# A change to a kernel

A Trainium2 kernel in raw Bass. Each change is traced through the code before it is run; then its result is given, and at the end why.

## The inputs

The reference program's inputs, by name, type and shape:

~~~text
L0_attn_a_hidden_states: float32 [16, 1024, 256]
L0_attn_a_Wq: float32 [256, 256]
L0_attn_a_Wk: float32 [256, 256]
L0_attn_a_Wv: float32 [256, 256]
L0_attn_a_Wb: float32 [256, 4]
L0_attn_a_conv_q_w: float32 [256, 4]
L0_attn_a_conv_k_w: float32 [256, 4]
L0_attn_a_conv_v_w: float32 [256, 4]
L0_attn_a_local_w: float32 [256, 7]
L0_attn_a_mid_w: float32 [256, 25]
L0_attn_a_r_w1: float32 [312, 624]
L0_attn_a_r_b1: float32 [624]
L0_attn_a_r_w2: float32 [624, 16]
L0_attn_a_r_b2: float32 [16]
L0_attn_a_mix_w: float32 [4, 64]
L0_attn_a_onorm_w: float32 [64]
L0_attn_a_Wo: float32 [256, 256]
L0_attn_b_w_qkv: float32 [768, 256]
L0_attn_b_w_out: float32 [256, 256]
L0_ffn_slot_init: float32 [64, 256]
L0_ffn_slot_scale: float32 [64, 1]
L0_ffn_w1: float32 [128, 512]
L0_ffn_b1: float32 [128]
L0_ffn_w2: float32 [64, 128]
L0_ffn_b2: float32 [64]
L0_ffn_gru_wih: float32 [768, 256]
L0_ffn_gru_whh: float32 [768, 256]
L0_ffn_gru_bih: float32 [768]
L0_ffn_gru_bhh: float32 [768]
L0_ffn_wv: float32 [256, 256]
L0_ffn_bv: float32 [256]
L0_ffn_wo: float32 [256, 256]
L0_ffn_bo: float32 [256]
L0_ffn_tau: float32 [1]
~~~

## The kernel

This version passes the check below. Parts that the changes do not touch are left out, as marked.

~~~python
from collections import namedtuple
from contextlib import ExitStack
import numpy as np
import concourse.bass as bass
from concourse import mybir
ALU = mybir.AluOpType
ACT = mybir.ActivationFunctionType
AX = mybir.AxisListType
F32 = mybir.dt.float32
BF16 = mybir.dt.bfloat16
P = 128
SEQS, L, D = 16, 1024, 256
T = L // P
HALVES = D // P
BANK = 512
NB = L // BANK
H, DH = 4, 64
MID, LOCAL = 25, 7
SHIFTS, CG = 4, 32
GROUPS = D // CG
MID_STEPS, LOCAL_STEPS = -(-MID // SHIFTS), -(-LOCAL // SHIFTS)
PAD = SHIFTS * (MID_STEPS - 1)
# ... lines 23 to 25 left out
HC = -(-HID // P)
HLAST = HID - (HC - 1) * P
FLOOR = 0.01
EPS = 1e-5
SLOTS, FH, TOPK = 64, 128, 8
# ... lines 31 to 34 left out
CHUNK = 32
BLOCKS = P // CHUNK
def chain_of(eng, sem):
    count = [0]
    def settle(ins):
        count[0] += 1
        ins.then_inc(sem, 1)
        eng.wait_ge(sem, count[0])
    return settle
def bc(ap, n):
    return ap.unsqueeze(len(ap.shape)).to_broadcast(list(ap.shape) + [n])
def named(kind, **things):
# ... lines 47 to 54 stand in the diff
    first = nums[0]
    for here, after in zip(nums, nums[1:] + [None]):
        if after != here + 1:
            nc.sync.sem_clear(range(first, here + 1))
            first = after
def setup(nc, w, k, ps, s, ones_rows):
    with ExitStack() as tmp:
        def sb(name, shape, dt=F32):
            return tmp.enter_context(nc.sbuf_tensor(name, shape, dt))
# ... lines 64 to 86 left out
        with nc.Block() as block:
            @block.sync
            def _(sp):
# ... lines 90 to 122 left out
                for dst, src in loads:
                    dst = dst if isinstance(dst, bass.AP) else dst[:]
                    sp.dma_start(dst, src, allow_slow_non_contiguous=True).then_inc(s.loaded, 16)
# ... lines 126 to 131 left out
            def _(pool):
                nc.gpsimd.memset(mean64[:], 1.0 / SLOTS).then_inc(s.const, 1)
                nc.gpsimd.memset(k.mhalf[:], -0.5).then_inc(s.const, 1)
                nc.gpsimd.memset(k.xn[:, :, D:D + 1], 1.0).then_inc(s.const, 1)
                pool.wait_ge(s.const, 2)
                pool.wait_ge(s.mix_square, 1)
                nc.gpsimd.tensor_tensor(mixv[:, 1, :], mixv[:, 0, :], k.mhalf[:, 0:HALVES], ALU.pow).then_inc(s.mix_square, 1)
                nc.gpsimd.memset(ones[:], 1.0).then_inc(s.const, 1)
# ... lines 140 to 210 left out
def norm_statistics(nc, k, s, settle, x, u):
    pair = slice(2 * u, 2 * u + 2)
    for t in (2 * u, 2 * u + 1):
        last = nc.vector.bn_stats(k.stats[:, t, :], x[:, t, :])
    settle(last)
    for t in (2 * u, 2 * u + 1):
        last = nc.vector.bn_aggr(k.mv[:, t, :], k.stats[:, t, :])
    settle(last)
    nc.vector.tensor_scalar(k.negm[:, pair], k.mv[:, pair, 0], -1.0, None, ALU.mult).then_inc(s.var, 1)
    nc.vector.tensor_scalar(k.vare[:, pair], k.mv[:, pair, 1], EPS, None, ALU.add).then_inc(s.var, 1)
def inverse_deviations(nc, k, s, pool):
    for u in range(T // 2):
        pair = slice(2 * u, 2 * u + 2)
        pool.wait_ge(s.var, 2 * (u + 1))
        nc.gpsimd.tensor_tensor(k.rstd[:, pair], k.vare[:, pair], k.mhalf[:, 0:2], ALU.pow).then_inc(s.rstd, 1)
        pool.wait_ge(s.rstd, 2 * u + 1)
        nc.gpsimd.tensor_tensor(k.shift[:, pair], k.rstd[:, pair], k.negm[:, pair], ALU.mult).then_inc(s.rstd, 1)
# ... lines 228 to 234 left out
def add_with_statistics(nc, k, s, dve, settle, out, base=None):
# ... lines 236 to 240 left out
def keep_warm(nc, k, scratch, n):
    for _ in range(n):
        nc.tensor.matmul(scratch, k.identb[:, 0:P], k.identb[:], start=True, stop=True)
# ... lines 244 to 250 left out
def turn_normed_act(nc, k, ps, s, act):
    for n in range(NB):
        act.wait_ge(s.xn_turned, HALVES * n + 1)
        nc.scalar.activation(k.xnT[:, 0, n * BANK:(n + 1) * BANK], ps[:, 4 + HALVES * n, :], ACT.Copy).then_inc(s.xn0, 1)
def turn_normed_dve(nc, k, ps, s, dve):
    for n in range(NB):
        dve.wait_ge(s.xn_turned, HALVES * n + 2)
        nc.vector.tensor_copy(k.xnT[:, 1, n * BANK:(n + 1) * BANK], ps[:, 4 + HALVES * n + 1, :]).then_inc(s.xn1, 1)
def first_norm(nc, k, ps, s, io):
    with nc.Block() as block:
        @block.scalar
        def _(act):
            for t in range(T):
                act.wait_ge(s.rstd, 2 * (t // 2 + 1))
                normalise_tile(nc, k, k.x0, t).then_inc(s.next_normed, 1)
            turn_normed_act(nc, k, ps, s, act)
        @block.vector
        def _(dve):
            settle = chain_of(dve, s.dve)
            dve.wait_ge(io.loaded, 16)
            for u in range(T // 2):
                norm_statistics(nc, k, s, settle, k.x0, u)
            turn_normed_dve(nc, k, ps, s, dve)
        @block.gpsimd
        def _(pool):
            inverse_deviations(nc, k, s, pool)
        @block.tensor
        def _(pe):
            pe.wait_ge(s.next_normed, T)
            turn_normed_pe(nc, k, ps, s)
    clear(nc, s)
def early_features(m):
    return m.prob[:].rearrange("p n c -> p (n c)").rearrange("p (t f h) -> p t f h", t=T, h=H)
def substitution_tensors(m):
# ... lines 285 to 292 stand in the diff
        rows, solved = slice(j + 1, CHUNK), slice(0, j + 1)
        shape = [P, CHUNK - 1 - j, j + 1]
        settle(nc.vector.tensor_tensor(product[:, rows, solved], X[:, j:j + 1, solved].to_broadcast(shape),
                                       block_a[:, rows, j:j + 1].to_broadcast(shape), ALU.mult))
        last = nc.vector.tensor_tensor(X[:, rows, solved], X[:, rows, solved], product[:, rows, solved], ALU.add)
# ... lines 298 to 313 stand in the diff
            nc.gpsimd.memset(pre[:, :, :, 0:3], 0.0).then_inc(s.padded, 1)
# ... lines 315 to 347 stand in the diff
                for u in range(T // 2):
                    if i == 1:
                        pe.wait_ge(s.tm, u + 1)
                    for j in range(2):
                        for a in range(HALVES):
# ... lines 353 to 366 stand in the diff
                        u = (i * HALVES + a) * NB + n
                        if u >= 4:
                            pe.wait_ge(s.pre, u - 3)
                        for c in range(HALVES):
# ... lines 371 to 407 stand in the diff
                        act.wait_ge(s.proj, u + 1)
                        if i == 2:
                            act.wait_ge(s.conv, a + 1)
                        nc.scalar.activation(pre[:, i % 2, a, 3 + n * BANK:3 + (n + 1) * BANK], ps[:, u % 4, :],
                                             ACT.Copy).then_inc(s.pre, 1)
# ... lines 413 to 461 stand in the diff
                        ins = nc.vector.scalar_tensor_tensor(acc[:, a, :], src[:, j:j + L], k.cw[:, tap, a, j:j + 1],
                                                             acc[:, a, :], ALU.mult, ALU.add)
                        if j < 3:
                            settle(ins)
# ... lines 466 to 594 stand in the diff
    C, HALF = CHUNK, 2 * CHUNK
    B0, B1, B2, B3 = (slice(C * b, C * (b + 1)) for b in range(BLOCKS))
    TOP, LOW = slice(0, HALF), slice(HALF, P)
    KSU, O, ST, KQ, AT_T, L5, L6 = 0, 1, 2, (3, 4), 5, 6, 7
    with ExitStack() as tmp:
        def sb(name, shape):
            return tmp.enter_context(nc.sbuf_tensor(name, shape, F32))
# ... lines 602 to 611 left out
        def bank(b, n, first=0):
# ... lines 613 to 621 left out
        steps = [[step - lag for lag in LAGS] for step in range(T + LAGS[-1])]
        with nc.Block() as block:
            @block.gpsimd
            def _(pool):
                nc.gpsimd.memset(AT5[:], 0.0).then_inc(s.zeroed, 1)
                nc.gpsimd.memset(Z[:], 0.0).then_inc(s.zeroed, 1)
                nc.gpsimd.memset(S[:], 0.0).then_inc(s.zeroed, 1)
                for t0, _, _, _, _, t in steps:
                    if t0 < T:
                        if t0 >= 2:
                            pool.wait_ge(s.summed, t0 - 1)
                        for n, (i, j) in enumerate(((0, 1), (0, 2), (1, 2))):
                            nc.gpsimd.tensor_tensor(squares[:, t0 % 2, 1 + n, :], paths[i][:, t0, :], paths[j][:, t0, :],
                                                    ALU.mult).then_inc(s.products, 1)
                    if t >= 0:
# ... lines 637 to 639 left out
                        for n in range(3):
                            nc.gpsimd.tensor_tensor(with_delta[:, t % 2, 1 + n, :], m.delta_tm[:, t, :], paths[n][:, t, :],
                                                    ALU.mult).then_inc(s.d_products, 1)
            @block.tensor
            def _(pe):
                for t0, t1, t2, t3, t4, t in steps:
                    if t == -1:
                        keep_warm(nc, k, ps[:, O, :], 10)
                    if t >= 0:
# ... lines 649 to 651 left out
                        for h in range(H):
                            rows = slice(DH * (h % 2), DH * (h % 2) + DH)
# ... lines 654 to 691 left out
                    if t >= 0:
                        pe.wait_ge(s.r, t + 1)
                        pe.wait_ge(s.t6, t + 1)
                        for h in range(H):
                            last = nc.tensor.matmul(ps[:, KSU, D + h * DH:D + (h + 1) * DH], TT[:, t, h * P:(h + 1) * P],
                                                    r[:, b, h * DH:(h + 1) * DH], start=False, stop=True,
                                                    skip_group_check=True)
# ... lines 699 to 711 left out
                    if t >= 0:
                        pe.wait_ge(s.u, t + 1)
                        if t < T - 1:
                            for a in range(HALVES):
                                last = nc.tensor.matmul(ps[:, ST, a * P:(a + 1) * P], m.k_tm[:, t, a * P:(a + 1) * P],
                                                        u[:, b, a * P:(a + 1) * P], start=(t == 0 and a == 0), stop=False,
                                                        skip_group_check=True)
                            last.then_inc(s.s_ps, 1)
                        pe.wait_ge(s.attn, 2 * (t + 1))
                        for h in range(H):
                            last = nc.tensor.matmul(ps[:, O, h * DH:(h + 1) * DH], attnT[:, b, h * P:(h + 1) * P],
                                                    u[:, b, h * DH:(h + 1) * DH], start=False, stop=True,
                                                    skip_group_check=True)
# ... lines 725 to 844 left out
def route(nc, k, m, ps, s):
    with ExitStack() as tmp:
        def sb(name, shape):
            return tmp.enter_context(nc.sbuf_tensor(name, shape, F32))
# ... lines 849 to 948 left out
def mix_and_project(nc, k, m, ps, s):
    with ExitStack() as tmp:
        def sb(name, shape):
            return tmp.enter_context(nc.sbuf_tensor(name, shape, F32))
# ... lines 953 to 960 left out
        SUMS = 6
# ... lines 962 to 967 left out
            def _(pool):
                for n in range(NB):
                    cols = slice(n * GN, (n + 1) * GN)
                    pool.wait_ge(s.scale_in, n + 1)
                    nc.gpsimd.tensor_tensor(scale[:, cols], ms[:, cols], k.mhalf[:, 0:GN], ALU.pow).then_inc(s.scale, 1)
                inverse_deviations(nc, k, s, pool)
# ... lines 974 to 992 left out
            def _(act):
                for n in range(NB):
                    for a in range(HALVES):
                        act.wait_ge(s.mixed, HALVES * n + a + 1)
                        nc.scalar.activation(sqT[:, a, half(n)], ps[:, HALVES * n + a, :], ACT.Square,
                                             scale=k.mixc[:, a:a + 1]).then_inc(s.square, 1)
                    for a in range(HALVES):
                        nc.scalar.activation(mT[:, a, half(n)], ps[:, HALVES * n + a, :], ACT.Copy).then_inc(s.kept, 1)
                for n in range(NB):
                    act.wait_ge(s.scale, n + 1)
                    nc.scalar.activation(of(wide, n), bc(scale[:, n * GN:(n + 1) * GN], DH), ACT.Copy).then_inc(s.wide, 1)
                normalise(nc, k, s, act, k.x1)
# ... lines 1005 to 1056 left out
def slot_ffn(nc, k, ps, s, tag, io=None, store=None, load=None):
    with ExitStack() as tmp:
        def sb(name, shape):
            return tmp.enter_context(nc.sbuf_tensor(name, shape, F32))
        hT = sb(f"{tag}_ht", [FH, L])
        lg = sb(f"{tag}_lg", [P, T, SLOTS])
        left = sb(f"{tag}_left", [P, T, SLOTS])
# ... lines 1064 to 1238 left out
            def _(pool):
                inverse_deviations(nc, k, s, pool)
            if store is not None:
                @block.sync
                def _(sp):
                    sp.dma_start(k.x0[:], load).then_inc(io.loaded, 16)
                    for n in range(NB):
                        half = slice(n * (T // NB), (n + 1) * (T // NB))
                        sp.wait_ge(s.x_out, (n + 1) * (T // 2 // NB))
                        sp.dma_start(store[:, half], k.x1[:, half]).then_inc(io.stored, 16)
# ... lines 1249 to 1253 left out
STEPS = [(n, kt) for n in range(NB) for kt in range((n + 1) * (BANK // P))]
NSTEPS = len(STEPS)
# ... lines 1256 to 1292 left out
def softmax_attention(nc, k, ps, s, stacked, ones_rows):
    with ExitStack() as tmp:
        def sb(name, shape, dt=F32):
            return tmp.enter_context(nc.sbuf_tensor(name, shape, dt))
# ... lines 1297 to 1497 left out
        with nc.Block() as block:
            @block.gpsimd
            def _(pool):
                settle = chain_of(pool, s.pool)
                nc.gpsimd.memset(va[:, :, :, AD:AD + 1], 1.0).then_inc(s.const, 1)
                for u in range(2 * HALVES * NB):
                    i, a, n = unit(u)
                    cols = slice(n * BANK, (n + 1) * BANK)
                    pool.wait_ge(s.second, u + 1)
                    nc.gpsimd.tensor_tensor(parts[i][:, 2, a, cols], rest[:, u, :], parts[i][:, 1, a, cols],
                                            ALU.subtract).then_inc(s.third, 1)
                for h in range(AG * NB):
                    split_max_pool(pool, settle, h)
                inverse_deviations(nc, k, s, pool)
            @block.tensor
            def _(pe):
# ... lines 1514 to 1531 left out
                for gs in range(AG * NSTEPS):
                    first, end = max_ops_before(gs), max_ops_before(gs + 1)
# ... lines 1534 to 1578 left out
            def _(act):
                def part(u, which):
# ... lines 1581 to 1604 left out
            def _(dve):
                settle = chain_of(dve, s.dve)
                turn_normed_dve(nc, k, ps, s, dve)
                for u in range(2 * HALVES * NB):
                    i, a, n = unit(u)
                    dve.wait_ge(s.first, u + 1)
# ... lines 1611 to 1638 left out
            def _(sp):
                def stack(g, which, cols, done):
                    a, low = g // 2, (g % 2) * GH * AD
                    sp.wait_ge((s.first, s.second, s.third)[which], done)
# ... lines 1643 to 1648 left out
                def rows(h):
                    g, n = h // NB, h % NB
                    sp.wait_ge(s.ring_out, turn_use(h) + 1)
                    sp.dma_start(qs[NCOMB * AD:QROWS, g % NBUF, :, n * BANK:(n + 1) * BANK],
                                 mrow[:, h % 2, :]).then_inc((s.m_rows0, s.m_rows1)[n], 16)
# ... lines 1654 to 1664 left out
                for which in range(3):
                    stack(2, which, whole, 8)
                rows(2)
                rows(3)
                sp.wait_ge(s.scores, NSTEPS * GH)
                for which in range(3):
                    stack(3, which, whole, 8)
                for h in range(4, AG * NB):
                    rows(h)
# ... lines 1674 to 1685 stand in the diff
    "mi": "part mixed square kept summed scale_in scale wide spread ot out",
    "ff": "h_ps h logits shifted exp alpha gathered at_ps alphat gi git_ps git gates rz_in rz n_in n mem memt_ps memt "
          "values_ps values out x_out next_normed next_turned next_kept",
    "sa": "const ones first second third rest qk_ps v_ps v_out slot_ready slot_free merged split m_turned m_rows0 m_rows1 scores ring_out "
          "sums o_out osb_turned pool stacked_late out turned ot1",
}
def sequence(nc, k, ps, s, stacked, bounce, ones_rows, store, load):
    with ExitStack() as first:
        def sf(name, shape):
            return first.enter_context(nc.sbuf_tensor(name, shape, F32))
        paths = sf("paths", [P, PATHS, T, D])
        m = named(
            "DeltaTensors",
            kT=sf("kT", [P, HALVES, L]), qT=sf("qT", [P, HALVES, L]),
            paths=paths, local_tm=paths[:, 0], mid_tm=paths[:, 1], v_tm=paths[:, 2], delta_tm=paths[:, 3],
            feats=k.xn[:, :, 0:FEATS],
            k_tm=sf("k_tm", [P, T, D]), ev=k.x1,
            beta=sf("beta", [P, T * H]), ss=sf("ss", [P, 2, T * H]),
            rn=sf("rn", [P, 2, T * H]), negd=sf("negd", [P, T * H]), e=sf("e", [P, T * H]),
            prob=sf("prob", [P, T * H, PATHS]))
        with ExitStack() as inner:
            pre = inner.enter_context(nc.sbuf_tensor("pre", [P, 2, HALVES, 3 + L], F32))
# ... lines 1708 to 1715 stand in the diff
    slot_ffn(nc, k, ps, s["ff"], "ffa")
    softmax_attention(nc, k, ps, s["sa"], stacked, ones_rows)
    slot_ffn(nc, k, ps, s["ff"], "ffb", s["io"], store=store, load=load)
def build(nc, w, y):
    with ExitStack() as ctx:
        def sb(name, shape, dt=F32):
            return ctx.enter_context(nc.sbuf_tensor(name, shape, dt))
        ps = ctx.enter_context(nc.psum_tensor("ps", [P, 8, BANK], F32))
        k = named(
            "Constants",
            wq=sb("wq", [P, HALVES, D]), wk=sb("wk", [P, HALVES, D]), wv=sb("wv", [P, HALVES, D]),
            wb=sb("wb", [P, HALVES, H]), cw=sb("cw", [P, 3, HALVES, 4]),
            stack=sb("stack", [P, (MID_STEPS + LOCAL_STEPS) * GROUPS, CG]),
# ... lines 1729 to 1731 left out
            ident=sb("ident", [P, P]), identb=sb("identb", [P, 4 * P], BF16),
            incl=sb("incl", [P, P]),
            causal=sb("causal", [P, P], BF16), causalT=sb("causalT", [P, P], BF16), ones2=sb("ones2", [P, 2]),
            invtau=sb("invtau", [P, 1]), w1x=sb("w1x", [P, HALVES, FH]), w2T=sb("w2T", [FH, SLOTS]),
            b2=sb("b2", [P, SLOTS]), wihT=sb("wihT", [P, HALVES, 3 * D]), hs=sb("hs", [SLOTS, D]),
            hbias=sb("hbias", [FH, 1]), grz=sb("grz", [SLOTS, 2 * D]), hn=sb("hn", [SLOTS, D]),
            bihn=sb("bihn", [SLOTS, D]), wvo=sb("wvo", [P, HALVES, D]), bvo=sb("bvo", [SLOTS, D]),
            wqkvT=sb("wqkvT", [P, HALVES, 3 * D]), woutT=sb("woutT", [P, HALVES, D]),
            mhalf=sb("mhalf", [P, 2 * T * H]),
# ... lines 1741 to 1751 stand in the diff
        bounce = nc.dram_tensor("bounce", [3, BLOCKS, T * H, CHUNK, CHUNK], F32, kind="Internal").ap()
        with nc.Block() as block:
            @block.sync
            def _(sp):
                sp.dma_start(k.x0[:], next_x_view[SEQS - 1]).then_inc(s["io"].loaded, 16)
                sp.sem_inc(s["io"].stored, 16 * NB)
        first_norm(nc, k, ps, s["ff"], s["io"])
        with nc.Fori(0, SEQS) as b:
            sequence(nc, k, ps, s, stacked, bounce, ones_rows, y_view[b], next_x_view[b])
        with nc.Block() as block:
            @block.sync
            def _(sp):
                sp.wait_ge(s["io"].loaded, 16)
                sp.wait_ge(s["io"].stored, 16 * NB)
def laid_out(inputs):
    def a(name):
        return np.asarray(inputs[name])
    def lags(w, taps, steps):
        padded = np.zeros((D, SHIFTS * steps), w.dtype)
        padded[:, :taps] = w[:, ::-1]
        return padded.reshape(GROUPS, CG, steps, SHIFTS).transpose(3, 1, 2, 0).reshape(P, steps * GROUPS)
    def rows(v, n):
        return np.broadcast_to(v.reshape(1, -1), (n, v.size))
# ... lines 1775 to 1777 left out
    own, ffn = "L0_attn_a_", "L0_ffn_"
# ... lines 1779 to 1814 left out
~~~

## The check

Each version is built for the chip and then run in the instruction-level simulator with its race detector on. The run must end, and the outputs must be finite and agree with the reference within bounds. A version can fail by a data race, a semaphore race, a deadlock, NaN or inf, wrong values, a read of memory that it has not written, or a refusal by the build. The simulator fills memory that was never written with NaN and refuses most reads of bytes that still belong to an earlier tile.

## Change 1, to the kernel above

~~~diff
--- before.py
+++ after.py
@@ -47,8 +47,8 @@
     return namedtuple(kind, things)(**things)
 def by_blocks(ap, n):
     return ap[:].rearrange("p t (h n) -> p (t h) n", n=n)
-def sems(nc, ctx, prefix, names, common=()):
-    own = {n: ctx.enter_context(nc.semaphore(f"{prefix}_{n}")) for n in names.split()}
+def sems(nc, ctx, prefix, names, common=(), lent=()):
+    own = {n: lent[i] if lent else ctx.enter_context(nc.semaphore(f"{prefix}_{n}")) for i, n in enumerate(names.split())}
     return named("Semaphores", **own, **{n: x for n, x in zip(COMMON.split(), common)})
 def clear(nc, s):
     nums = sorted(x.num for x in s)
@@ -285,8 +285,8 @@
     def two_squares(ap):
         flat = ap.rearrange("p t d -> p (t d)").rearrange("p (s i j) -> p s i j", i=CHUNK, j=CHUNK)
         return flat[:, 0], flat[:, 1]
-    return two_squares(m.delta_tm) + two_squares(m.local_tm)
-EARLY_COLUMNS = 6
+    block_a, (X, XT) = two_squares(m.delta_tm)[0], two_squares(m.local_tm)
+    return block_a, XT, X, XT
 def substitute(nc, dve, settle, m, columns):
     block_a, product, X, _ = substitution_tensors(m)
     for j in columns:
@@ -298,16 +298,25 @@
         if j < columns[-1]:
             settle(last)
     return last
-def project_and_convolve(nc, k, m, rep, pre, A, bounce, ps, s, io):
+def project_and_convolve(nc, k, m, rep, pre, A, TT, bounce, ps, s, lc, io):
     def channel_major(ap):
         return ap.rearrange("p t d -> p (t d)").rearrange("p (a l) -> p a l", a=HALVES)
-    vT, acc = channel_major(m.delta_tm), channel_major(m.ev[:])
+    vT = channel_major(m.delta_tm)
+    accs = [channel_major(m.k_tm[:]), channel_major(m.v_tm), channel_major(m.k_tm[:])]
     sq = [channel_major(m.local_tm), channel_major(m.mid_tm)]
     outs = [m.kT, vT, m.qT]
-    AB = 6
+    AB, SUMS = 6, 7
     TAPS = (1, 2, 0)
     GRAM = (4, 0, 2, 4)
     BETA, SS = slice(0, T * H), (slice(2 * T * H, 3 * T * H), slice(4 * T * H, 5 * T * H))
+    Xd = m.delta_tm
+    block_a, product, X, XT = substitution_tensors(m)
+    def out_cm(a, col, n):
+        r, c = 4 * a + col // D, col % D
+        return k.xn[:, r:r + n // D, 0:D] if n >= D else k.xn[:, r, c:c + n]
+    units = [(c, a, n) for c in range(2) for a in range(HALVES) for n in range(NB)]
+    def rows(b):
+        return slice(CHUNK * b, CHUNK * (b + 1))
     with nc.Block() as block:
         @block.gpsimd
         def _(pool):
@@ -315,33 +324,55 @@
             pool.wait_ge(s.padded, 1)
             nc.gpsimd.memset(rep[:, :, 0:PAD + SHIFTS - 1], 0.0).then_inc(s.padded, 1)
             X = substitution_tensors(m)[2]
-            pool.wait_ge(s.sums, 1)
+            pool.wait_ge(s.sums, HALVES)
             nc.gpsimd.memset(X, 0.0).then_inc(s.unit, 1)
             pool.wait_ge(s.unit, 1)
             nc.gpsimd.memset(X.rearrange("p i j -> p (i j)")[:, 0:CHUNK * CHUNK:CHUNK + 1], 1.0).then_inc(s.unit, 1)
+            pool.wait_ge(s.conv, 3 * HALVES)
+            nc.gpsimd.memset(TT, 0.0).then_inc(lc.zeroed, 1)
+            pool.wait_ge(s.ss, 2)
+            nc.gpsimd.tensor_tensor(m.rn[:], m.ss[:], k.mhalf[:].rearrange("p (i n) -> p i n", i=2),
+                                    ALU.pow).then_inc(lc.rnorm, 1)
+            pool.wait_ge(lc.inverse, 1)
+            nc.gpsimd.memset(Xd[:], 0.0).then_inc(lc.zeroed, 1)
         @block.sync
         def _(sp):
+            def copies(a):
+                sp.wait_ge(s.silu, HALVES + a + 1)
+                for sh in range(SHIFTS):
+                    for g in range(P // CG):
+                        sp.dma_start(rep[CG * sh:CG * (sh + 1), a * (P // CG) + g, PAD + sh:PAD + L],
+                                     vT[CG * g:CG * (g + 1), a, 0:L - sh]).then_inc((s.rep0, s.rep1)[a], 16)
             sp.wait_ge(s.padded, 2)
-            sp.wait_ge(s.silu, 2 * HALVES)
-            for sh in range(SHIFTS):
-                for g in range(P // CG):
-                    sp.dma_start(rep[CG * sh:CG * (sh + 1), g::P // CG, PAD + sh:PAD + L],
-                                 vT[CG * g:CG * (g + 1), :, 0:L - sh]).then_inc(s.rep, 16)
+            copies(0)
+            copies(1)
             sp.wait_ge(s.a, T)
             for b in range(BLOCKS):
                 part = slice(CHUNK * b, CHUNK * (b + 1))
                 sp.dma_start(bounce[0, b].rearrange("g r c -> r g c"),
                              by_blocks(A, P)[part, :, part]).then_inc(s.blocks_out, 16)
-            sp.wait_ge(s.rep, 16 * SHIFTS * (P // CG))
+            sp.wait_ge(s.rep0, 16 * SHIFTS * (P // CG))
             sp.wait_ge(s.blocks_out, 16 * BLOCKS)
             block_a = substitution_tensors(m)[0]
             sp.wait_ge(s.turned, T)
-            sp.dma_start(block_a, bounce[0].rearrange("b g r c -> (b g) r c")).then_inc(s.blocks, 16)
+            sp.dma_start(block_a, bounce[0].rearrange("b g r c -> (b g) r c")).then_inc(lc.blocks, 16)
+            sp.wait_ge(lc.inverse, 1)
+            sp.dma_start(bounce[1].rearrange("b g r c -> (b g) r c"), X).then_inc(lc.inverse_out, 16)
+            sp.wait_ge(lc.inverse, 2)
+            sp.dma_start(bounce[2].rearrange("b g r c -> (b g) r c"), XT).then_inc(lc.inverse_out, 16)
+            sp.wait_ge(lc.inverse_out, 32)
+            sp.wait_ge(lc.zeroed, 2)
+            for b in range(BLOCKS):
+                if b < 3:
+                    left = CHUNK * (b % 2)
+                    sp.dma_start(by_blocks(Xd, 2 * CHUNK)[rows(b), :, left:left + CHUNK],
+                                 bounce[1, b].rearrange("g r c -> r g c")).then_inc(lc.inverse_in, 16)
+                sp.dma_start(by_blocks(TT, P)[rows(b), :, rows(b)],
+                             bounce[2, b].rearrange("g r c -> r g c")).then_inc(lc.inverse_in, 16)
+            sp.wait_ge(lc.inverse_in, 16 * (2 * BLOCKS - 1))
         @block.tensor
         def _(pe):
             def to_token_major(i):
-                if i == 0:
-                    keep_warm(nc, k, ps[:, 7, :], 14)
                 pe.wait_ge(s.silu, HALVES * (i + 1))
                 if i == 0:
                     pe.wait_ge(s.a, 6)
@@ -353,14 +384,30 @@
                             last = nc.tensor.transpose(ps[:, u, j * D + a * P:j * D + (a + 1) * P],
                                                        outs[i][:, a, (2 * u + j) * P:(2 * u + j + 1) * P], k.ident[:])
                     last.then_inc(s.turned, 1)
-            def sums_of_squares(i):
-                for a in range(HALVES):
-                    pe.wait_ge(s.squared, HALVES * i + a + 1)
-                    for t in range(T):
-                        first = SS[i].start + t * H + 2 * a
-                        last = nc.tensor.matmul(ps[:, AB, first:first + 2], sq[i][:, a, t * P:(t + 1) * P], k.ones2[:],
-                                                start=False, stop=True, skip_group_check=True)
+            def sums_of_squares(i, a):
+                pe.wait_ge(s.squared, HALVES * i + a + 1)
+                for t in range(T):
+                    first = SS[i].start + t * H + 2 * a
+                    last = nc.tensor.matmul(ps[:, SUMS, first:first + 2], sq[i][:, a, t * P:(t + 1) * P], k.ones2[:],
+                                            start=(i == 0 and a == 0 and t == 0), stop=True, skip_group_check=True)
                 last.then_inc(s.sums, 1)
+            def betas(t):
+                for c in range(HALVES):
+                    last = nc.tensor.matmul(ps[:, AB, t * H:(t + 1) * H], k.xnT[:, c, t * P:(t + 1) * P],
+                                            k.wb[:, c, :], start=(t == 0 and c == 0), stop=(c == HALVES - 1),
+                                            skip_group_check=True)
+                if t == T - 1:
+                    last.then_inc(s.beta, 1)
+            def gram(u):
+                for j in range(2):
+                    t = 2 * u + j
+                    for h in range(H):
+                        part = slice(DH * (h % 2), DH * (h % 2) + DH)
+                        kt = m.kT[part, h // 2, t * P:(t + 1) * P]
+                        col = (2 * j + h // 2) * P
+                        last = nc.tensor.matmul(ps[:, GRAM[u] + h % 2, col:col + P], kt, kt,
+                                                start=(j == 0 and h < 2), stop=True, skip_group_check=True)
+                last.then_inc(s.gram, 1)
             for i, w in enumerate((k.wk, k.wv, k.wq)):
                 for a in range(HALVES):
                     for n in range(NB):
@@ -371,37 +418,59 @@
                             last = nc.tensor.matmul(ps[:, u % 4, :], w[:, c, a * P:(a + 1) * P],
                                                     k.xnT[:, c, n * BANK:(n + 1) * BANK],
                                                     start=(c == 0), stop=(c == HALVES - 1))
-                        last.then_inc(s.proj, 1)
-            for t in range(T):
-                for c in range(HALVES):
-                    last = nc.tensor.matmul(ps[:, AB, t * H:(t + 1) * H], k.xnT[:, c, t * P:(t + 1) * P],
-                                            k.wb[:, c, :], start=(t == 0 and c == 0), stop=(c == HALVES - 1),
-                                            skip_group_check=True)
-            last.then_inc(s.beta, 1)
+                            if c == HALVES - 1:
+                                last.then_inc(s.proj, 1)
+                            if i == 2:
+                                betas(HALVES * (u - 8) + c)
+            pe.wait_ge(s.silu, HALVES)
+            gram(0)
+            pe.wait_ge(s.pre, 3 * HALVES * NB)
+            gram(1)
+            sums_of_squares(0, 0)
+            gram(2)
+            sums_of_squares(0, 1)
             pe.wait_ge(s.tanh, 1)
-            sums_of_squares(0)
-            pe.wait_ge(s.pre, 3 * HALVES * NB)
-            for u in range(T // 2):
-                if u == 3:
-                    pe.wait_ge(s.a, 2)
-                for j in range(2):
-                    t = 2 * u + j
-                    for h in range(H):
-                        part = slice(DH * (h % 2), DH * (h % 2) + DH)
-                        kt = m.kT[part, h // 2, t * P:(t + 1) * P]
-                        col = (2 * j + h // 2) * P
-                        last = nc.tensor.matmul(ps[:, GRAM[u] + h % 2, col:col + P], kt, kt,
-                                                start=(j == 0 and h < 2), stop=True, skip_group_check=True)
-                last.then_inc(s.gram, 1)
+            keep_warm(nc, k, ps[:, AB, :], 6)
+            pe.wait_ge(s.a, 2)
+            gram(3)
+            pe.wait_ge(s.ss, 1)
+            for a in range(HALVES):
+                sums_of_squares(1, a)
             to_token_major(0)
-            keep_warm(nc, k, ps[:, 7, :], 4)
-            pe.wait_ge(s.ss, 1)
-            sums_of_squares(1)
             to_token_major(1)
-            keep_warm(nc, k, ps[:, 7, :], 14)
+            keep_warm(nc, k, ps[:, AB, :], 4)
+            pe.wait_ge(s.padded, 2)
+            pe.wait_ge(s.a, T)
+            pe.wait_ge(s.ss, 2)
+            for u, (c, a, n) in enumerate(units):
+                steps, base = ((MID_STEPS, 0), (LOCAL_STEPS, MID_STEPS))[c]
+                if u in (0, NB):
+                    pe.wait_ge((s.rep0, s.rep1)[a], 16 * SHIFTS * (P // CG))
+                if u >= 4:
+                    pe.wait_ge(lc.evac, u - 3)
+                for j in range(steps):
+                    for g in range(P // CG):
+                        gg = a * (P // CG) + g
+                        last = nc.tensor.matmul(
+                            ps[CG * g:CG * (g + 1), 4 + u % 4, :], k.stack[:, (base + j) * GROUPS + gg, :],
+                            rep[:, gg, PAD + n * BANK - SHIFTS * j:PAD + (n + 1) * BANK - SHIFTS * j],
+                            start=(j == 0), stop=(j == steps - 1))
+                last.then_inc(lc.conv, 1)
+                if u % 4 == 3:
+                    c = u // 4
+                    pe.wait_ge(lc.evac, u + 1)
+                    for v in range(T // 2):
+                        pe.wait_ge(*((lc.tm, v + 1) if c else (s.tm, T)))
+                        for j in range(2):
+                            for aa in range(HALVES):
+                                last = nc.tensor.transpose(
+                                    ps[:, v, j * D + aa * P:j * D + (aa + 1) * P],
+                                    out_cm(aa, (2 * v + j) * P, P), k.ident[:])
+                        last.then_inc(lc.turned, 1)
+            keep_warm(nc, k, ps[:, 4, :], 8)
         @block.scalar
         def _(act):
-            def evacuate(i, halves=range(HALVES)):
+            def evacuate(i, halves):
                 for a in halves:
                     for n in range(NB):
                         u = (i * HALVES + a) * NB + n
@@ -413,49 +482,65 @@
             def silu(i, halves=range(HALVES)):
                 for a in halves:
                     act.wait_ge(s.conv, HALVES * i + a + 1)
-                    nc.scalar.activation(outs[i][:, a, :], acc[:, a, :], ACT.Silu).then_inc(s.silu, 1)
-            def square(i):
-                act.wait_ge(s.silu, HALVES * (2 * i + 1))
-                for a in range(HALVES):
-                    nc.scalar.activation(sq[i][:, a, :], outs[2 * i][:, a, :], ACT.Square).then_inc(s.squared, 1)
+                    nc.scalar.activation(outs[i][:, a, :], accs[i][:, a, :], ACT.Silu).then_inc(s.silu, 1)
+            def square(i, a):
+                act.wait_ge(s.silu, HALVES * 2 * i + a + 1)
+                nc.scalar.activation(sq[i][:, a, :], outs[2 * i][:, a, :], ACT.Square).then_inc(s.squared, 1)
             def first_tap(i, a):
                 act.wait_ge(s.padded, 1)
-                if i == 0:
-                    act.wait_ge(io.stored, 16 * NB)
                 act.wait_ge(s.pre, (i * HALVES + a + 1) * NB)
-                if i:
-                    act.wait_ge(s.silu, HALVES * (i - 1) + a + 1)
-                nc.scalar.activation(acc[:, a, :], pre[:, i % 2, a, 0:L], ACT.Copy,
+                if i == 2:
+                    act.wait_ge(s.silu, a + 1)
+                nc.scalar.activation(accs[i][:, a, :], pre[:, i % 2, a, 0:L], ACT.Copy,
                                      scale=k.cw[:, TAPS[i], a, 0:1]).then_inc(s.tap, 1)
             def to_token_major(i, dst):
                 for u in range(T // 2):
                     act.wait_ge(s.turned, i * (T // 2) + u + 1)
                     nc.scalar.activation(dst[:, 2 * u:2 * u + 2, :].rearrange("p t d -> p (t d)"), ps[:, u, :],
                                          ACT.Copy).then_inc(s.tm, 1)
+            for i in range(2):
+                for a in range(HALVES):
+                    evacuate(i, (a,))
+                    first_tap(i, a)
+            silu(0)
             for a in range(HALVES):
-                evacuate(0, (a,))
-                first_tap(0, a)
-            evacuate(1)
-            for a in range(HALVES):
-                silu(0, (a,))
-                first_tap(1, a)
-            square(0)
-            evacuate(2)
+                evacuate(2, (a,))
+                first_tap(2, a)
+                silu(1, (a,))
+                square(0, a)
             act.wait_ge(s.beta, 1)
             nc.scalar.activation(m.beta[:], ps[:, AB, BETA], ACT.Tanh, scale=0.5).then_inc(s.tanh, 1)
             for a in range(HALVES):
-                silu(1, (a,))
-                first_tap(2, a)
-            silu(2)
+                silu(2, (a,))
+                square(1, a)
             to_token_major(0, m.k_tm[:])
-            square(1)
             to_token_major(1, m.v_tm)
+            act.wait_ge(s.tm, T)
+            act.wait_ge(s.sums, 2 * HALVES)
+            act.wait_ge(io.stored, 16 * NB)
+            nc.scalar.activation(m.ev[:], m.v_tm, ACT.Square).then_inc(lc.square, 1)
+            for c, dst in enumerate((m.mid_tm, m.local_tm)):
+                for u in range(4 * c, 4 * c + 4):
+                    a, n = units[u][1:]
+                    act.wait_ge(lc.conv, u + 1)
+                    nc.scalar.activation(out_cm(a, n * BANK, BANK), ps[:, 4 + u % 4, :].rearrange("p (r d) -> p r d", d=D),
+                                         ACT.Copy).then_inc(lc.evac, 1)
+                    if u == 4:
+                        act.wait_ge(lc.summed, 1)
+                        act.wait_ge(lc.tm, T // 2)
+                        nc.scalar.activation(m.ev[:], m.mid_tm, ACT.Square).then_inc(lc.square, 1)
+                if c:
+                    act.wait_ge(lc.inverse_out, 32)
+                for v in range(T // 2):
+                    act.wait_ge(lc.turned, c * (T // 2) + v + 1)
+                    nc.scalar.activation(dst[:, 2 * v:2 * v + 2, :].rearrange("p t d -> p (t d)"),
+                                         ps[:, v, :], ACT.Copy).then_inc(lc.tm, 1)
         @block.vector
         def _(dve):
             settle = chain_of(dve, s.dve)
-            def convolve(i, halves=range(HALVES)):
-                tap = TAPS[i]
-                for a in halves:
+            def convolve(i):
+                tap, acc = TAPS[i], accs[i]
+                for a in range(HALVES):
                     dve.wait_ge(s.tap, HALVES * i + a + 1)
                     src = pre[:, i % 2, a, :]
                     for j in range(1, 4):
@@ -466,129 +551,44 @@
                         else:
                             ins.then_inc(s.conv, 1)
             dve.wait_ge(s.padded, 1)
-            convolve(0)
-            convolve(1)
+            for i in range(3):
+                convolve(i)
             dve.wait_ge(s.tanh, 1)
             settle(nc.vector.tensor_scalar(m.beta[:], m.beta[:], 0.5, 0.5, ALU.mult, ALU.add))
-            dve.wait_ge(s.sums, 1)
-            nc.vector.tensor_scalar(m.ss[:, 0, :], ps[:, AB, SS[0]], 1e-12, None, ALU.add).then_inc(s.ss, 1)
+            dve.wait_ge(s.sums, HALVES)
+            nc.vector.tensor_scalar(m.ss[:, 0, :], ps[:, SUMS, SS[0]], 1e-12, None, ALU.add).then_inc(s.ss, 1)
             dve.wait_ge(s.ss, 1)
             settle(nc.vector.reciprocal(m.negd[:], m.ss[:, 0, :]))
             settle(nc.vector.tensor_tensor(m.negd[:], m.negd[:], m.beta[:], ALU.mult))
             settle(nc.vector.tensor_scalar(m.negd[:], m.negd[:], -1.0, None, ALU.mult))
-            for half in range(HALVES):
-                convolve(2, (half,))
-                for u in (2 * half, 2 * half + 1):
-                    dve.wait_ge(s.gram, u + 1)
-                    for odd in range(2):
-                        nc.vector.tensor_tensor(
-                            by_blocks(A, P)[:, 2 * u * H + odd:(2 * u + 2) * H:2],
-                            ps[:, GRAM[u] + odd, :].rearrange("p (g n) -> p g n", n=P),
-                            bc(m.negd[:, 2 * u * H + odd:(2 * u + 2) * H:2], P), ALU.mult).then_inc(s.a, 1)
-            dve.wait_ge(s.sums, 2)
-            nc.vector.tensor_scalar(m.ss[:, 1, :], ps[:, AB, SS[1]], 1e-12, None, ALU.add)
-            dve.wait_ge(s.blocks, 16)
+            for u in range(T // 2):
+                dve.wait_ge(s.gram, u + 1)
+                for odd in range(2):
+                    nc.vector.tensor_tensor(
+                        by_blocks(A, P)[:, 2 * u * H + odd:(2 * u + 2) * H:2],
+                        ps[:, GRAM[u] + odd, :].rearrange("p (g n) -> p g n", n=P),
+                        bc(m.negd[:, 2 * u * H + odd:(2 * u + 2) * H:2], P), ALU.mult).then_inc(s.a, 1)
+            dve.wait_ge(s.sums, 2 * HALVES)
+            nc.vector.tensor_scalar(m.ss[:, 1, :], ps[:, SUMS, SS[1]], 1e-12, None, ALU.add).then_inc(s.ss, 1)
             dve.wait_ge(s.unit, 2)
-            substitute(nc, dve, settle, m, range(EARLY_COLUMNS))
-    clear(nc, io)
-    clear(nc, s)
-def long_convolutions(nc, k, m, rep, TT, bounce, ps, s):
-    Xd = m.delta_tm
-    block_a, product, X, XT = substitution_tensors(m)
-    def out_cm(a, col, n):
-        r, c = 4 * a + col // D, col % D
-        return k.xn[:, r:r + n // D, 0:D] if n >= D else k.xn[:, r, c:c + n]
-    units = [(c, a, n) for c in range(2) for a in range(HALVES) for n in range(NB)]
-    def rows(b):
-        return slice(CHUNK * b, CHUNK * (b + 1))
-    with nc.Block() as block:
-        @block.gpsimd
-        def _(pool):
-            nc.gpsimd.memset(TT, 0.0).then_inc(s.zeroed, 1)
-            nc.gpsimd.tensor_tensor(m.rn[:], m.ss[:], k.mhalf[:].rearrange("p (i n) -> p i n", i=2),
-                                    ALU.pow).then_inc(s.rnorm, 1)
-            pool.wait_ge(s.inverse, 1)
-            nc.gpsimd.memset(Xd[:], 0.0).then_inc(s.zeroed, 1)
-        @block.sync
-        def _(sp):
-            sp.wait_ge(s.inverse, 1)
-            sp.dma_start(bounce[1].rearrange("b g r c -> (b g) r c"), X).then_inc(s.inverse_out, 16)
-            sp.wait_ge(s.inverse, 2)
-            sp.dma_start(bounce[2].rearrange("b g r c -> (b g) r c"), XT).then_inc(s.inverse_out, 16)
-            sp.wait_ge(s.inverse_out, 32)
-            sp.wait_ge(s.zeroed, 2)
-            for b in range(BLOCKS):
-                if b < 3:
-                    left = CHUNK * (b % 2)
-                    sp.dma_start(by_blocks(Xd, 2 * CHUNK)[rows(b), :, left:left + CHUNK],
-                                 bounce[1, b].rearrange("g r c -> r g c")).then_inc(s.inverse_in, 16)
-                sp.dma_start(by_blocks(TT, P)[rows(b), :, rows(b)],
-                             bounce[2, b].rearrange("g r c -> r g c")).then_inc(s.inverse_in, 16)
-            sp.wait_ge(s.inverse_in, 16 * (2 * BLOCKS - 1))
-        @block.tensor
-        def _(pe):
-            for u, (c, a, n) in enumerate(units):
-                steps, base = ((MID_STEPS, 0), (LOCAL_STEPS, MID_STEPS))[c]
-                if u >= 4:
-                    pe.wait_ge(s.evac, u - 3)
-                for j in range(steps):
-                    for g in range(P // CG):
-                        gg = a * (P // CG) + g
-                        last = nc.tensor.matmul(
-                            ps[CG * g:CG * (g + 1), u % 4, :], k.stack[:, (base + j) * GROUPS + gg, :],
-                            rep[:, gg, PAD + n * BANK - SHIFTS * j:PAD + (n + 1) * BANK - SHIFTS * j],
-                            start=(j == 0), stop=(j == steps - 1))
-                last.then_inc(s.conv, 1)
-                if u % 4 == 3:
-                    c = u // 4
-                    pe.wait_ge(s.evac, u + 1)
-                    for v in range(T // 2):
-                        if c:
-                            pe.wait_ge(s.tm, v + 1)
-                        for j in range(2):
-                            for aa in range(HALVES):
-                                last = nc.tensor.transpose(
-                                    ps[:, 4 + v, j * D + aa * P:j * D + (aa + 1) * P],
-                                    out_cm(aa, (2 * v + j) * P, P), k.ident[:])
-                        last.then_inc(s.turned, 1)
-            keep_warm(nc, k, ps[:, 0, :], 8)
-        @block.scalar
-        def _(act):
-            nc.scalar.activation(m.ev[:], m.v_tm, ACT.Square).then_inc(s.square, 1)
-            for c, dst in enumerate((m.mid_tm, m.local_tm)):
-                for u in range(4 * c, 4 * c + 4):
-                    a, n = units[u][1:]
-                    act.wait_ge(s.conv, u + 1)
-                    nc.scalar.activation(out_cm(a, n * BANK, BANK), ps[:, u % 4, :].rearrange("p (r d) -> p r d", d=D),
-                                         ACT.Copy).then_inc(s.evac, 1)
-                    if u == 4:
-                        act.wait_ge(s.summed, 1)
-                        act.wait_ge(s.tm, T // 2)
-                        nc.scalar.activation(m.ev[:], m.mid_tm, ACT.Square).then_inc(s.square, 1)
-                if c:
-                    act.wait_ge(s.inverse_out, 32)
-                for v in range(T // 2):
-                    act.wait_ge(s.turned, c * (T // 2) + v + 1)
-                    nc.scalar.activation(dst[:, 2 * v:2 * v + 2, :].rearrange("p t d -> p (t d)"),
-                                         ps[:, 4 + v, :], ACT.Copy).then_inc(s.tm, 1)
-        @block.vector
-        def _(dve):
-            settle = chain_of(dve, s.dve)
-            substitute(nc, dve, settle, m, range(EARLY_COLUMNS, CHUNK - 1)).then_inc(s.inverse, 1)
-            dve.wait_ge(s.inverse, 1)
-            nc.vector.tensor_copy(XT, X.rearrange("p i j -> p j i")).then_inc(s.inverse, 1)
+            dve.wait_ge(lc.blocks, 16)
+            substitute(nc, dve, settle, m, range(CHUNK - 1)).then_inc(lc.inverse, 1)
+            dve.wait_ge(lc.inverse, 1)
+            nc.vector.tensor_copy(XT, X.rearrange("p i j -> p j i")).then_inc(lc.inverse, 1)
             early = early_features(m)
             for i, path in enumerate((m.v_tm, m.mid_tm)):
-                dve.wait_ge(s.square, i + 1)
+                dve.wait_ge(lc.square, i + 1)
                 nc.vector.tensor_reduce(early[:, :, 3 - i, :], m.ev[:].rearrange("p t (h d) -> p t h d", h=H), AX.X, ALU.add)\
-                    .then_inc(s.summed, 1)
+                    .then_inc(lc.summed, 1)
                 nc.vector.tensor_reduce(early[:, :, 1 - i, :], path.rearrange("p t (h d) -> p t h d", h=H), AX.X, ALU.add)
-            dve.wait_ge(s.summed, 2)
-            dve.wait_ge(s.rnorm, 1)
+            dve.wait_ge(lc.summed, 2)
+            dve.wait_ge(lc.rnorm, 1)
             settle(nc.vector.tensor_tensor(m.e[:], m.rn[:, 0, :], m.beta[:], ALU.mult))
             nc.vector.tensor_tensor(m.ev[:].rearrange("p t (h d) -> p (t h) d", h=H),
                                     m.v_tm[:].rearrange("p t (h d) -> p (t h) d", h=H), bc(m.e[:], DH), ALU.mult)
+    clear(nc, io)
     clear(nc, s)
+    clear(nc, lc)
 LAGS = (0, 1, 1, 1, 1, 2)
 def delta_rule(nc, k, m, A, TT, ps, s):
     Xd = m.delta_tm[:].rearrange("p t (h n) -> p (t h) n", n=2 * CHUNK)
@@ -1674,12 +1674,13 @@
         clear(nc, stacked)
         clear(nc, s)
 COMMON = "dve var rstd xn_turned xn0 xn1"
-SET_OF = {"su": 0, "pc": 0, "lc": 1, "dr": 0, "ro": 1, "mi": 0, "ff": 1, "sa": 0}
+SET_OF = {"su": 1, "pc": 2, "dr": 1, "ro": 0, "mi": 1, "ff": 0, "sa": 1}
+LENT_BY = {"ro": "pc"}
 SETUP_SEMS = "loaded all_in const prepared hs pe back kept mix_square"
 SEMS = {
     "io": "loaded stored",
-    "pc": "padded proj pre tap conv silu beta tanh turned tm squared sums ss gram a blocks_out blocks unit rep",
-    "lc": "square summed conv evac turned tm zeroed rnorm inverse inverse_out inverse_in",
+    "pc": "padded proj pre tap conv silu beta tanh turned tm squared sums ss gram a blocks_out unit rep0 rep1",
+    "lc": "blocks square summed conv evac turned tm zeroed rnorm inverse inverse_out inverse_in",
     "dr": "zeroed products square summed d_products d_square d_summed at_ps at5 at6 y5_ps z "
           "x_ps x10 t01 t23 y6_ps y6 t_ps t6 kq attn ks r u_ps u s_ps state o o_out",
     "ro": "feats ft_ps ft h1_ps h1 partial_ps partial logits shifted exp",
@@ -1708,8 +1709,7 @@
             TT = pre[:].rearrange("p i a l -> p (i a l)")[:, 0:T * H * P].rearrange("p (t n) -> p t n", t=T)
             A = inner.enter_context(nc.sbuf_tensor("A", [P, T, H * P], F32))
             with nc.sbuf_tensor("rep", [P, GROUPS, PAD + L], F32) as rep:
-                project_and_convolve(nc, k, m, rep, pre, A, bounce, ps, s["pc"], s["io"])
-                long_convolutions(nc, k, m, rep, TT, bounce, ps, s["lc"])
+                project_and_convolve(nc, k, m, rep, pre, A, TT, bounce, ps, s["pc"], s["lc"], s["io"])
             delta_rule(nc, k, m, A, TT, ps, s["dr"])
         route(nc, k, m, ps, s["ro"])
         mix_and_project(nc, k, m, ps, s["mi"])
@@ -1741,11 +1741,13 @@
             x0=sb("x0", [P, T, D]), x1=sb("x1", [P, T, D]), xn=sb("xn", [P, T, D + 1]), xnT=sb("xnT", [P, HALVES, L]),
             stats=sb("stats", [P, T, 6]), mv=sb("mv", [P, T, 2]), vare=sb("vare", [P, T]), negm=sb("negm", [P, T]), shift=sb("shift", [P, T]), rstd=sb("rstd", [P, T]),
         )
-        common = [sems(nc, ctx, f"common{i}", COMMON) for i in range(2)]
+        common = [sems(nc, ctx, f"common{i}", COMMON) for i in range(3)]
         ones_rows = nc.dram_tensor("ones_rows", [QROWS - NCOMB * AD, NBUF, GH, L], BF16, kind="Internal").ap()
         with ExitStack() as early:
             setup(nc, w, k, ps, sems(nc, early, "su", SETUP_SEMS, common[SET_OF["su"]]), ones_rows)
-        s = {n: sems(nc, ctx, n, names, () if n == "io" else common[SET_OF[n]]) for n, names in SEMS.items()}
+        s = {}
+        for n, names in SEMS.items():
+            s[n] = sems(nc, ctx, n, names, common[SET_OF[n]] if n in SET_OF else (), s[LENT_BY[n]] if n in LENT_BY else ())
         stacked = [ctx.enter_context(nc.semaphore(f"sa_stacked{g}")) for g in range(AG)]
         next_x_view = w["x"].rearrange("b (t p) d -> b p t d", p=P)
         y_view = y.rearrange("b (t p) d -> b p t d", p=P)
~~~

### Trace

1. The diff, hunk by hunk.
- `sems` gains `lent`. `LENT_BY` lends pc's semaphores to ro, there are three common sets, and lc has none.
- `substitution_tensors`: `product` becomes `XT` (second half of `local_tm`) and leaves `delta_tm`.
- `project_and_convolve` absorbs `long_convolutions`. `acc` moves from `m.ev` to `k_tm`/`v_tm`/`k_tm`, and the sums go to bank 7.
- Pool: X waits for `sums` 2, and the TT, rn and Xd work joins this block.
- SP: the copies are split into `rep0`/`rep1`, and the wait before `block_a` names only `rep0`. The inverse DMAs join.
- PE: betas, grams and sums are reordered. Convolutions use banks 4 to 7 and transposes banks 0 to 3.
- ACT and DVE: reordered, and the second block's work is appended.
- The `sequence` and `build` calls follow.

2. Semaphores. Phase sets run ff 0, pc 2, dr 1, ro 0, mi 1, ff 0, sa 1, ff 0, so no neighbours share one. `su` (1) precedes `first_norm` (0). The visible ro list has 10 names and pc has 19. `clear` handles gaps in the numbers. `rep0` counts 16 DMAs, 256 in all, and is awaited only at 256; `rep1` likewise, by PE at `u == NB` = 2, where a becomes 1. No partial DMA count is used.

3. PE start. Projections u = 0..11 use banks u%4. From u = 4 they wait `pre` u-3, and u = 11 needs 8, which `evacuate` of i = 0 and 1 supplies. `betas(HALVES * (u - 8) + c)` runs t = 0..7 into bank 6; start is set only at t = 0, c = 0. The Trainium skill's PSUM page has later columns overwrite where the bit is clear, so beta is right. `proj` is incremented at c = 1.

4. Grams and sums. gram(0) uses banks 4,5 after `silu` 2. gram(1) and gram(2) use 0,1 and 2,3 after `pre` 12. gram(3) reuses 4,5 after `s.a` 2. `sums_of_squares` starts bank 7 once; columns 64..95 and 128..159 are disjoint. Does PE write bank 7 while DVE reads it? `pe.wait_ge(s.ss, 1)` stands before the second set, and `s.ss` 2 before the convolutions. Bank 6 is warmed only after `tanh` 1. No collision appears.

5. Token major and convolutions. Banks 0..3 are retaken after `s.a` 6; the second pass waits `s.tm` u+1. Convolution u = 0 into bank 4 waits `s.a` 8; u = 4 waits `evac` 1; u = 7 waits `evac` 4. Transposes at u = 3 wait `(s.tm, T)`, at u = 7 `lc.tm` v+1. The write of `k.xn` at u = 4 waits `lc.conv` 5, and that matmul follows the transposes on PE, whose matmuls complete in program order.

6. `acc` reuse. first_tap(2, a) overwrites `k_tm` half a after `silu` a+1. The `k_tm` token-major copy waits `turned` 1, and PE reaches that transpose only after `squared` 4, hence after `silu` 6. `v_tm` is read by silu(1), done by `silu` 4, before the transposes of i = 1. `m.ev` waits `io.stored` 32. `mid_tm` is rewritten after `s.sums` 4, and `local_tm` after `inverse_out` 32. These close.

7. `pre` and TT. evacuate(2) waits `conv` a+1. The TT memset waits `s.conv` 6, which follows every tap and DVE read of `pre`. X is cleared after `sums` 2, when PE has finished `local_tm`; `product` is written after `unit` 2. XT is written after `inverse` 1, so the last product has been read.

8. Deadlock? ACT stops after evac 5 for `lc.summed` 1. DVE gets there after `lc.square` 1 and the substitution, which needs `lc.blocks`. SP issues that after `s.a` 8, `rep0`, `blocks_out` and `s.turned` 8. None needs a later ACT step. PE waiting at u = 7 needs `evac` 8, which ACT gives once freed. No cycle.

9. `delta_tm`. `vT` is its channel-major view. Half a = 0 is elements 0..1023 and half a = 1 is 1024..2047 of each partition. `copies(1)` reads `vT[CG * g:CG * (g + 1), a, 0:L - sh]` with a = 1 and increments `rep1`. Does the `block_a` DMA overwrite it? `block_a` is `flat[:, 0]`, 0..1023, and `rep0` 256 covers its readers; `turned` 8 covers the transposes. That write is safe, and moving `product` keeps DVE off the upper half.

10. The Xd memset writes all 2048 elements: `nc.gpsimd.memset(Xd[:], 0.0)`, after `pool.wait_ge(lc.inverse, 1)`. Which wait orders it after `copies(1)`? Pool's earlier waits are `padded`, `sums` 2, `unit`, `conv` 6 and `ss` 2, none from `rep1`. `lc.inverse` comes from DVE after `lc.blocks` 16; SP issued that DMA after `rep0`, `blocks_out`, `s.a` and `turned`. The only wait on `rep1` is PE's at u = 2. It feeds `lc.conv` 3 and then ACT, and neither leads into the first `lc.inverse`. The old `s.rep` total covered both halves.

11. Does SP's queue order close it? `copies(1)` precedes the `block_a` DMA in issue order. The Trainium skill's DMA page says completion is not FIFO per issuing engine and names the completion semaphore as the author's ordering. It also says that, within one queue of one engine, a later completion means an earlier descriptor has finished reading. All these DMAs have outer sizes of 32 or 128, so each uses 16 engines, and silicon would probably be safe. By semaphores alone the 16 upper-half reads and the memset are unordered. How the detector treats queue order is not shown.

12. Weighing. Values, banks and progress come out sound; the long substitution makes stale data in `rep` unlikely. The one open access is the Pool memset of `delta_tm`'s upper half against the `rep1` DMA reads, with no semaphore path on any schedule. The forecast is a data race, with a pass possible if same-queue order is credited.

Verdict before the run: it fails with a data race (chance of passing: 39 in 100).

### Result

The version passed the check. It also gave the right result on a Trainium2 chip.

## Why change 1 passed

A near version failed with a semaphore race:

~~~text
SemaphoreRace: DVE (I-1763) increments semaphore 100:common0_dve from 0 to 1 but is not ordered after SP (I-1140), which cleared it: on hardware the increment may land before that and be discarded.
~~~

From that version to this one:

~~~diff
--- before.py
+++ after.py
@@ -48,6 +48,6 @@
 def by_blocks(ap, n):
     return ap[:].rearrange("p t (h n) -> p (t h) n", n=n)
-def sems(nc, ctx, prefix, names, common=()):
-    own = {n: ctx.enter_context(nc.semaphore(f"{prefix}_{n}")) for n in names.split()}
+def sems(nc, ctx, prefix, names, common=(), lent=()):
+    own = {n: lent[i] if lent else ctx.enter_context(nc.semaphore(f"{prefix}_{n}")) for i, n in enumerate(names.split())}
     return named("Semaphores", **own, **{n: x for n, x in zip(COMMON.split(), common)})
 def clear(nc, s):
@@ -346,4 +346,5 @@
             sp.wait_ge(s.padded, 2)
             copies(0)
+            copies(1)
             sp.wait_ge(s.a, T)
             for b in range(BLOCKS):
@@ -351,5 +352,4 @@
                 sp.dma_start(bounce[0, b].rearrange("g r c -> r g c"),
                              by_blocks(A, P)[part, :, part]).then_inc(s.blocks_out, 16)
-            copies(1)
             sp.wait_ge(s.rep0, 16 * SHIFTS * (P // CG))
             sp.wait_ge(s.blocks_out, 16 * BLOCKS)
@@ -1675,5 +1675,6 @@
         clear(nc, s)
 COMMON = "dve var rstd xn_turned xn0 xn1"
-SET_OF = {"su": 0, "pc": 0, "lc": 1, "dr": 0, "ro": 1, "mi": 0, "ff": 1, "sa": 0}
+SET_OF = {"su": 1, "pc": 2, "dr": 1, "ro": 0, "mi": 1, "ff": 0, "sa": 1}
+LENT_BY = {"ro": "pc"}
 SETUP_SEMS = "loaded all_in const prepared hs pe back kept mix_square"
 SEMS = {
@@ -1741,9 +1742,11 @@
             stats=sb("stats", [P, T, 6]), mv=sb("mv", [P, T, 2]), vare=sb("vare", [P, T]), negm=sb("negm", [P, T]), shift=sb("shift", [P, T]), rstd=sb("rstd", [P, T]),
         )
-        common = [sems(nc, ctx, f"common{i}", COMMON) for i in range(2)]
+        common = [sems(nc, ctx, f"common{i}", COMMON) for i in range(3)]
         ones_rows = nc.dram_tensor("ones_rows", [QROWS - NCOMB * AD, NBUF, GH, L], BF16, kind="Internal").ap()
         with ExitStack() as early:
             setup(nc, w, k, ps, sems(nc, early, "su", SETUP_SEMS, common[SET_OF["su"]]), ones_rows)
-        s = {n: sems(nc, ctx, n, names, () if n == "io" else common[SET_OF[n]]) for n, names in SEMS.items()}
+        s = {}
+        for n, names in SEMS.items():
+            s[n] = sems(nc, ctx, n, names, common[SET_OF[n]] if n in SET_OF else (), s[LENT_BY[n]] if n in LENT_BY else ())
         stacked = [ctx.enter_context(nc.semaphore(f"sa_stacked{g}")) for g in range(AG)]
         next_x_view = w["x"].rearrange("b (t p) d -> b p t d", p=P)
~~~

The easiest place to break was the reuse of the common semaphores. `project_and_convolve` now ends with `clear(nc, s)` and `clear(nc, lc)`, and `delta_rule` follows at once; the removed `long_convolutions` no longer stands between them.

The near version's `SET_OF` gave both "pc" and "dr" set 0. Its message says a DVE increment of `common0_dve` from 0 to 1 was not ordered after the SP clear and on hardware may be discarded. The message names no phases; pc's clear and dr's first `settle` are the likely pair, because pc to dr is the only neighbouring pair in that table that shares a set. In the kernel before the change, "lc" on set 1 lay between them. The diff also moves `copies(1)` ahead of the block copies; that touches no common semaphore, and in both versions `copies(1)` is issued before the `block_a` DMA.

The passing line is `SET_OF = {"su": 1, "pc": 2, "dr": 1, "ro": 0, "mi": 1, "ff": 0, "sa": 1}`, with `range(3)` common sets. In running order the sets go 2, 1, 0, 1, 0, 1, 0 and back to 2, so a whole phase separates each clear from the next use. `LENT_BY` keeps that distance too: "ro" borrows pc's semaphores only after dr's block.

The deciding rule comes from the message: an increment must be ordered after the clear.

The trace in hindsight. Step 12 went wrong. It ranked the Pool memset of `delta_tm` against the `copies(1)` reads as a race because no semaphore path joins them, although step 11 had already found the rule that answers it. The Trainium skill's DMA page says that within one queue of one engine a later completion guarantees that earlier descriptors have finished reading.

`copies(1)` only reads `vT`. Its DMAs are issued on SP before the `block_a` DMA, and with outer sizes 32 and 128 each uses 16 engines. `dve.wait_ge(lc.blocks, 16)` precedes `lc.inverse`, on which the memset waits, so the reads are over. The "completion is not FIFO" passage concerns writes that land out of order and a later DMA that runs on fewer engines than an earlier one; neither is the case here, and step 12 let it outweigh the rule for reads. That the detector credits this order is likely; the message does not speak of it.

Step 2 visited the real risk and its set sequence is right, but it did not say why neighbours must differ: the SP clear is not ordered before the next phase's first increment.

To carry over. When two phases are merged or one is removed, list the remaining phases in running order, loop edge included, and check that no two neighbours share a semaphore set cleared between them. For a buffer that DMAs only read before it is overwritten, also check whether a later completed DMA on the same queue and engines closes those reads.
